# A change to a kernel

A Trainium2 kernel in Tile. Each change is traced through the code before it is run; then its result is given, and at the end why.

## The kernel

This version passes the check below. Parts that the changes do not touch are left out, as marked.

~~~python
import heapq
from collections import Counter
from contextlib import ExitStack, contextmanager
import numpy as np
import concourse.bass as bass
import concourse.tile as tile
from concourse import mybir
from concourse._compat import with_exitstack
from concourse.masks import make_identity
F32 = mybir.dt.float32
AF = mybir.ActivationFunctionType
ALU = mybir.AluOpType
AX = mybir.AxisListType
PSUM = bass.MemoryType.PSUM
DRAM = bass.MemoryType.DRAM
P = 128
B, C, L = 8, 384, 1024
KC = C // P
DI = 768
KD = DI // P
NS = 16
R = 24
# ... lines 23 to 28 stand in the diff
DQ = P // SQ
NQUAD = NS // SQ
NJ = DI // DQ
DP = 2 * DQ
NP = DI // DP
G = P // DQ
TG = T // G
POOL_TILES = True
NUM_GROUPS = 5
GS_B = B // NUM_GROUPS
NQ = NUM_GROUPS * GS_B
# ... lines 40 to 45 left out
MM = 0.86
# ... lines 47 to 59 left out
def c_act(n):
    return 0.25 + n * 0.00084
def c_dve(n):
    return 0.19 + n * 0.00102
# ... lines 64 to 67 left out
class Clock:
    WINDOW, LOW, HIGH = 3.413, 0.4, 0.82
    def __init__(self):
        self.window, self.busy, self.slow = 0, 0.0, True
    def run(self, now, cost):
        while cost > 0:
# ... lines 74 to 77 left out
            step = min(cost, MM / 2)
# ... lines 79 to 82 left out
class Ring:
    def __init__(self, make, bufs):
        self.make = make
        self.free = [0.0] * bufs
        self.made, self.taken = Counter(), Counter()
class Piece:
    def __init__(self, ring, lane, shape, name):
        self.ring, self.lane, self.shape, self.name = ring, lane, shape, name
        self.index, self.real = ring.made[lane], None
# ... lines 92 to 99 stand in the diff
        self.real, self.parts = real, {}
    def __getitem__(self, part):
        return self, part
class Op:
    __slots__ = (
        "engine", "cost", "emit", "prio", "slack", "table", "size",
        "wants", "next", "ready", "tiles", "others", "settle",
    )
class Plan:
    ENGINES = ("PE", "ACT", "DVE", "POOL", "SP")
    def __init__(self):
        self.ops = []
        self.prio = (0,)
# ... lines 113 to 117 left out
    def add(self, engine, cost, emit, r=(), w=(), claim=(), table=None, size=0, others=None):
        op = Op()
        op.engine, op.cost, op.emit, op.table = engine, cost, emit, table
        op.others, op.settle = others or {}, None
        op.size, op.prio = size, (*self.prio, len(self.ops))
        op.next, op.ready, op.tiles = [], 0.0, []
        op.slack = SLACK if self.prio[0] < 0 else 0.0
        deps = set()
        def parts_of(t):
            t, part = t if isinstance(t, tuple) else (t, None)
            if t not in op.tiles:
                op.tiles.append(t)
                if t.ring is not None:
                    t.left += 1
            if part is None:
                if None not in t.parts:
                    t.parts[None] = [None, []]
                return list(t.parts.values())
            if part not in t.parts:
                whole = t.parts.get(None)
                t.parts[part] = [whole[0], list(whole[1])] if whole else [None, []]
            return [t.parts[part]]
        for t in claim:
            t.left += 1
            op.tiles.append(t)
        for t in r:
            for p in parts_of(t):
                if p[0] is not None:
                    deps.add(p[0])
                p[1].append(op)
        for t in w:
            for p in parts_of(t):
                if p[0] is not None:
                    deps.add(p[0])
                deps.update(p[1])
                p[0], p[1] = op, []
        deps.discard(op)
        op.wants = len(deps)
        for d in deps:
            d.next.append(op)
        self.ops.append(op)
        return op
    def run(self):
# ... lines 161 to 165 left out
        table, dma_free, clock = None, 0.0, Clock()
# ... lines 167 to 208 left out
        while left:
# ... lines 210 to 253 left out
            if op.table is not None and op.table != table:
                cost += LOAD_TABLE
                table = op.table
# ... lines 257 to 266 left out
            for n in op.next:
# ... lines 268 to 270 left out
                ) + (DRAIN if e == "PE" != n.engine else 0.0))
# ... lines 272 to 275 left out
class Layer:
    def __init__(self, ctx, tc, a, out):
        self.tc, self.nc, self.a, self.out = tc, tc.nc, a, out
        self.plan = Plan()
        def pool(name, **kw):
            return ctx.enter_context(tc.tile_pool(name=name, bufs=1, **kw))
        self.const = pool("const")
        sbuf, psum, dram = pool("sbuf"), pool("psum", space=PSUM), pool("dram", space=DRAM)
        def ring(tag, bufs, where=sbuf):
            def make(shape, name):
# ... lines 286 to 299 stand in the diff
        }
        def handed(name, shape):
            return Fixed(dram.tile(shape, F32, name=name))
        self.dram = {}
        for b in range(B):
            self.dram["dt", b] = handed(f"dt_d{b}", [DI, L])
            self.dram["dtx", b] = handed(f"dtx_d{b}", [KC, P, 2 * L])
            for name in ("xc", "z", "yg"):
                self.dram[name, b] = handed(f"{name}_d{b}", [KD, 2, P, T])
            self.dram["rows", b] = handed(f"rows_d{b}", [2 * NS, L])
            if b < NQ:
                self.dram["mid", b] = handed(f"mid_d{b}", [C, L])
                self.dram["y1", b] = handed(f"y1_d{b}", [P, KH, L])
        self.bin = {
            "W1": handed("bin_w1", [KH, P, KC, P]), "W2": handed("bin_w2", [KC, P, KH, P]),
        }
        self.constants()
        first = psum.tile([P, T], F32, tag="y", name="first", bufs=1)
        self.nc.tensor.matmul(
            first, self.ones, self.one.to_broadcast([P, T]), start=True, stop=True
        )
        self.plan.spare = self.piece("mm", [P, T], "spare")
        self.plan.fill = lambda: self.nc.tensor.matmul(
            self.plan.spare.real[:, : 2 * P], self.ones,
            self.one.to_broadcast([P, 2 * P]), start=True, stop=True,
# ... lines 325 to 330 stand in the diff
        one, self.eps_m, self.eps_f = (small[:, i : i + 1] for i in range(3))
        for at, value in ((one, 1.0), (self.eps_m, E1 * E2), (self.eps_f, E_FFN)):
            nc.vector.memset(at, value)
        self.one, self.ones = one, one.to_broadcast([P, P])
        self.ident = ident = const.tile([P, P], F32, name="ident")
        make_identity(nc, ident)
        self.fold = const.tile([P, DQ], F32, name="fold")
        nc.vector.tensor_reduce(
            self.fold, ident.rearrange("p (d n) -> p d n", n=SQ), AX.X, ALU.add
        )
        self.join = const.tile([P, DP + 2 * NS], F32, name="join")
        nc.vector.memset(self.join, 0.0)
        for at, of, k in ((0, 0, R), (DQ, 0, R), (DP, DQ, 2 * NS)):
# ... lines 344 to 350 stand in the diff
            return v
        names = ("ln_w", "ln_b", "mlp_b2", "b2", "conv_b", "dt_proj_b", "D", "D_pair", "mlp_b1", "b1")
        sizes = [KC] * 4 + [KD] * 3 + [NP] + [KH] * 2
        vecs, at = vec("vecs", sum(sizes)), 0
        parts = {}
        for name, k in zip(names, sizes):
            parts[name], at = vecs[:, at : at + k], at + k
        self.ln_w, self.ln_b, self.mlp_b2, self.b2 = (parts[n] for n in names[:4])
        self.conv_b, self.dt_b, self.d_unit, self.d_pair = (parts[n] for n in names[4:8])
        self.mlp_b1, self.b1 = parts["mlp_b1"], parts["b1"]
        self.conv_w = const.tile([P, KD, 3], F32, name="conv_w")
        nc.scalar.dma_start(self.conv_w, a["conv_w"])
        self.a_neg = const.tile([P, NJ * NQUAD], F32, name="a_neg")
# ... lines 364 to 366 left out
    def load(self, to, view, src, r=(), size=0, cost=0.4):
        self.plan.add(
            "SP", cost, lambda: self.nc.sync.dma_start(view(to.real), src), r=r, w=[to],
            size=size,
        )
    def store(self, dst, frm, view, w, size, cost=0.4):
        t = frm[0] if isinstance(frm, tuple) else frm
        self.plan.add(
            "SP", cost, lambda: self.nc.sync.dma_start(dst, view(t.real)), r=[frm], w=w,
            size=size,
        )
    def rows_moved(self, t, parts, move, r, w):
        n = P // len(parts)
        for i, mem in enumerate(parts):
            self.plan.add(
                "SP", 0.35, lambda i=i, mem=mem: move(t.real[i * n : (i + 1) * n, :], mem),
                r=r, w=w(i), size=4 * n * T,
            )
    def weights(self, ring, k, src, r=()):
        w = self.piece(ring, [P, k, P], ring)
        self.load(w, lambda t: t, src, r=r, size=4 * P * k * P, cost=0.34)
        return w
    def matmuls(self, p, w, t, k0, n, start, stop, r, claim, w0=0):
# ... lines 390 to 396 stand in the diff
    def mm3(self, w, t, r, claim, name):
        p = self.piece("mm", [P, T], name)
        self.matmuls(p, w, t, 0, KC, True, True, r, claim)
        return p
    def act(self, out, in_, func, cost, r, w, table=None, **kw):
        self.plan.add(
            "ACT", cost,
            lambda: self.nc.scalar.activation(out(), in_(), func, **{
                k: v() if callable(v) else v for k, v in kw.items()
            }),
            r=r, w=w, table=table,
        )
    def affine(self, out, in_, r, w, bias=0.0, scale=1.0, n=T, pool=False):
        nc = self.nc
        plain = isinstance(bias, float) and isinstance(scale, float)
# ... lines 412 to 429 left out
    def norm(self, t, eps, scale):
        nc, add = self.nc, self.plan.add
# ... lines 432 to 443 left out
        def spread(src, name):
            p = self.piece("mm", [P, T], name)
            def emit():
                for g in range(G):
                    one = self.ident[:, g * DQ : g * DQ + 1].to_broadcast([P, P])
# ... lines 449 to 454 left out
        mean = self.piece("rstd", [P, TG], "mean")
        self.affine(lambda: mean.real, lambda: p_sum.real, [p_sum], [mean], scale=-1.0 / C, n=TG)
        p_mean = spread(mean, "p_mean")
        add("DVE", c_dve(KC * T), lambda: nc.vector.tensor_add(
            t.real, t.real, p_mean.real.unsqueeze(1).to_broadcast([P, KC, T])
        ), r=[p_mean], w=[t])
# ... lines 461 to 464 left out
        self.act(
            lambda: rstd.real, lambda: p_var.real, AF.Sqrt, c_act(TG), r=[p_var], w=[rstd],
            table="sqrt", bias=eps, scale=scale,
        )
        add("DVE", 0.93, lambda: nc.vector.reciprocal(rstd.real, rstd.real), w=[rstd])
        p_r = spread(rstd, "p_r")
        add("DVE", c_dve(KC * T), lambda: nc.vector.tensor_mul(
            t.real, t.real, p_r.real.unsqueeze(1).to_broadcast([P, KC, T])
        ), r=[p_r], w=[t])
    def s1(self, b):
        nc, a, add = self.nc, self.a, self.plan.add
        halo = self.piece("halo", [P, KD, 2], "halo")
        r_t, r_w, r_z, r_x = ("t_n", "w_b", "yg", "hid") if b == 1 else (
# ... lines 478 to 489 stand in the diff
            with self.plan.lane(14 if b == 1 else 4):
                self.load(t, lambda x: x, src, size=4 * P * KC * T)
                self.norm(t, self.eps_m, (1.0 + E2) / C)
                for k in range(KC):
                    self.affine(
                        lambda k=k: t.real[:, k, :], lambda k=k: t.real[:, k, :], [], [t[k]],
                        self.ln_b[:, k : k + 1], self.ln_w[:, k : k + 1], pool=True,
# ... lines 497 to 522 stand in the diff
                    self.affine(
                        lambda m=m: halo.real[:, m, :], lambda pm=pm: pm.real[:, T - 2 :], [pm],
                        [halo[m]], n=2,
                    )
# ... lines 527 to 550 stand in the diff
            def low(w=w, xc=xc, p_dbc=p_dbc):
                for k in range(KC):
# ... lines 553 to 559 stand in the diff
            self.affine(lambda dbc=dbc: dbc.real, lambda p_dbc=p_dbc: p_dbc.real, [p_dbc], [dbc])
            p_all = self.piece("mm", [P, T], "p_all")
            n_all = DP + 2 * NS
            add("PE", MM, lambda dbc=dbc, p_all=p_all: nc.tensor.matmul(
                p_all.real[:n_all, :], self.join, dbc.real, start=True, stop=True
            ), r=[dbc], w=[p_all])
            self.affine(
                lambda dbc=dbc: dbc.real[:n_all, :], lambda p_all=p_all: p_all.real[:n_all, :],
                [p_all], [dbc],
# ... lines 569 to 575 stand in the diff
                else:
                    w, before = self.weights(r_w, KC, a["dt_proj_w"][1]), w
                ws = [w, w] if k % KC != 2 else [before, w]
                pds = [self.piece("mm", [P, T], "p_dt") for _ in range(2)]
                def two(k=k, pds=pds, dbc=dbc, ws=ws):
                    for i in range(2):
                        rows = slice(i * DQ, (i + 1) * DQ)
                        nc.tensor.matmul(
# ... lines 584 to 617 stand in the diff
            self.scan(b, None, None)
    def scan(self, b, half, state):
        nc, add = self.nc, self.plan.add
        rows = self.dram["rows", b]
        both = range(2)
        halves = both if half is None else (half,)
        cols = slice(0, L) if half is None else HALVES[half]
        n = cols.stop - cols.start
        wide = L // n
        def load(to, view, src, r, size):
            self.plan.add("SP", 0.53, lambda: nc.sync.dma_start(view(), src), r=r, w=[to],
                          size=size)
        def quad_rows(i):
            r = self.piece(f"bc{i}", [P, n], f"bc{i}")
            src = rows.real[i * SQ : (i + 1) * SQ, cols].unsqueeze(0).to_broadcast([DQ, SQ, n])
            load(r, lambda: r.real, src, [rows[h] for h in halves], 4 * P * n)
            return r
        per_p = G // wide
        b_q, c_q = {}, {}
        for m in range(KC * per_p):
            p, r0 = m // per_p, m % per_p * wide
            py = self.piece("y", [P, T], "py")
            tiles = [[(2 * p + i, r0)] for i in both] if half is None else [
                [(2 * p + i, r0 + x) for i in both] for x in both]
            def rows_of(d, p=p, r0=r0):
                if half is None:
# ... lines 644 to 654 stand in the diff
            self.act(lambda py=py: py.real, lambda xr=xr: xr.real, AF.Identity, c_act(T),
                     r=[xr], w=[py], scale=skip[:, m : m + 1])
            dtxs = self.piece("dtx_r", [P, wide, n, 2], "dtx_r")
            d = self.dram["dtx", b]
            at = 2 * cols.start
            for x in range(wide):
                src = d.real[p, r0 + x :: G, at : at + 2 * n].unsqueeze(1)
                load(dtxs[x], lambda x=x, t=dtxs: t.real[:, x].rearrange("p n i -> p (n i)"),
                     src.to_broadcast([DQ, SQ, 2 * n]), [d[p, h] for h in halves], 8 * P * n)
            dts = []
            d = self.dram["dt", b]
            for groups in tiles:
                r = self.piece("dt_r", [P, wide, n], "dt_r")
# ... lines 668 to 680 stand in the diff
                )
                batch.append((q, u))
                if len(batch) < BATCH:
                    continue
                def sums(py=py, batch=batch):
                    for q, u in batch:
                        parts = [u.real[:, 0, h, i] for i in both for h in HALVES] if (
                            half is None) else [u.real[:, x, :, i] for i in both for x in both]
                        for g, hc in enumerate(parts):
                            nc.tensor.matmul(
                                py.real[g * DQ : (g + 1) * DQ, :], self.fold, hc,
                                start=False, stop=(q == NQUAD - 1), skip_group_check=True,
                            )
                with self.plan.lane(-1):
                    add("PE", SWITCH + BATCH * MM, sums, r=[u for _, u in batch], w=[py])
                batch = []
            zr = unit("z")
# ... lines 698 to 704 stand in the diff
                zr.real, py.real, zr.real
# ... lines 706 to 712 stand in the diff
        nc, add = self.nc, self.plan.add
        wide = len(cols[0])
        parts = [[u[0], u[1]]] if wide == 1 else [[u[0]], [u[1]]]
        def product(t, x, row):
            nc.gpsimd.tensor_mul(
                u.real[:, x], t.real[:, x], row.real.unsqueeze(2).to_broadcast([P, n, 2])
            )
        for x in range(wide):
            add("POOL", c_pair(2 * n), lambda x=x: product(dtxs, x, bq), r=[dtxs[x], bq],
                w=parts[x])
        for t, mine in enumerate(cols):
            da = self.piece("da", [P, wide, n], "da")
            dt_r = dts[t]
            for i, col in enumerate(mine):
                self.act(
# ... lines 728 to 730 left out
                    scale=self.a_neg[:, col : col + 1],
# ... lines 732 to 734 left out
            to = (lambda i: in_u(i)) if on_pool else (
# ... lines 736 to 749 left out
                    add("POOL", 0.2, lambda t=t, kept=kept: nc.gpsimd.tensor_copy(
                        kept(), u.real[:, t, n - 1, :]), r=[u[t]], w=keep)
# ... lines 752 to 765 left out
        if on_pool:
            for x in range(wide):
                add("POOL", c_pair(2 * n), lambda x=x: product(u, x, cq), r=[cq], w=parts[x])
    def s3(self, b):
        nc, a, add = self.nc, self.a, self.plan.add
        yg_d = self.dram["yg", b]
        for half, cols in enumerate(HALVES):
            t2 = self.piece("t_b", [P, KC, T], "t2")
            if b == B - 1:
                yg = self.last_yg[half]
                late = []
                for m in range(KC):
                    w = self.weights("w6_n" if m == KC - 1 else "w6", KD, a["out_proj_last"][m],
                                     r=[yg[KC]])
                    pm = self.piece("mm", [P, T], "p_out")
                    self.matmuls(pm, w, yg, 0, KD - 1, True, False,
# ... lines 782 to 792 stand in the diff
                    self.matmuls(pm, w, yg, KD - 1, 1, False, True, [yg[KD - 1]], [t2], KD - 1)
# ... lines 794 to 822 stand in the diff
                    )
                ), r=[po], w=[res])
                if b < NQ:
                    mid = self.dram["mid", b]
# ... lines 827 to 838 stand in the diff
        gs = n_out // NUM_GROUPS
        used = NUM_GROUPS * gs
        w_d = self.bin[name]
        src = self.a[name].rearrange("(k p) m -> p k m", p=P)
        by_columns = n_out > T
        pieces = [
            (slice(0, kt), slice(i, i + T)) if by_columns else
            (slice(i // T, i // T + KC * T // n_out), slice(0, n_out))
            for i in (range(0, n_out, T) if by_columns else range(0, kt * T, KC * T * T // n_out))
        ]
        def loaded(ks, ms):
# ... lines 850 to 856 stand in the diff
                pm = self.piece("mm", [P, ms.stop - ms.start], "p_sums")
            def total(ks=ks, w=w, pm=pm):
                for k in range(ks.start, ks.stop):
                    nc.tensor.matmul(
                        pm.real, self.ones, w.real[:, k - ks.start, :],
                        start=(k == 0), stop=(k == kt - 1),
# ... lines 863 to 878 stand in the diff
            def sign(w=w, m0=m0, n=n):
                for g in range(NUM_GROUPS):
                    lo, hi = max(g * gs - m0, 0), min((g + 1) * gs - m0, n)
                    if lo < hi:
                        wg = w.real[:, :, lo:hi]
                        nc.scalar.activation(wg, wg, AF.Sign, bias=mean.real[:, g : g + 1])
            add("ACT", c_act(KC * T) + 0.6, sign, r=[mean], w=[w])
            if m0 + n == used < n_out:
                add("POOL", 0.12, lambda w=w, n=n: nc.gpsimd.memset(w.real[:, :, n:], 0.0), w=[w])
            for m in range(ms.start // P, ms.stop // P):
                self.store(
                    w_d.real[m, :, ks, :], w,
                    lambda t, m=m, m0=m0: t[:, :, m * P - m0 : (m + 1) * P - m0],
                    [w_d[ks.start, m]], 4 * P * (ks.stop - ks.start) * P,
                )
    def quant_scale(self, mx, n):
        nc, add = self.nc, self.plan.add
# ... lines 896 to 898 left out
        add("DVE", 0.17, lambda: nc.vector.tensor_reduce(m1.real, mx.real, AX.X, ALU.max),
            r=[mx[k] for k in range(n)], w=[m1])
        self.act(lambda: diag.real, lambda: self.ident, AF.Identity, c_act(P), r=[m1], w=[diag],
                 scale=lambda: m1.real)
        add("PE", 0.25, lambda: nc.tensor.matmul(
            p_max.real, self.ones, diag.real, start=True, stop=True
        ), r=[diag], w=[p_max])
        def scale():
# ... lines 907 to 915 left out
    def clip(self, view, n, parts, q):
        self.plan.add("POOL", 0.13 + n * 0.0009, lambda: self.nc.gpsimd.tensor_scalar(
            view(), view(), q.real[:, 2:3], q.real[:, 1:2], ALU.min, ALU.max
        ), r=[q], w=parts)
    def ffn(self, b):
        nc, add = self.nc, self.plan.add
        y1_d, mid = self.dram["y1", b], self.dram["mid", b]
        mx = self.piece("small", [P, KH * 2], "mx1")
        tn = []
        for half, cols in enumerate(HALVES):
            t = self.piece("t_n", [P, KC, T], "tn")
            src = mid.real[:, cols].rearrange("(k p) l -> p k l", p=P)
            with self.plan.lane(6):
                self.load(t, lambda x: x, src, r=[mid[half, m] for m in range(KC)],
                          size=4 * P * KC * T)
                self.norm(t, self.eps_f, 1.0 / C)
            tn.append(t)
        w_d = self.bin["W1"]
        need = list(w_d.parts)
        for m in range(KH):
            w = self.weights("w_b", KC, w_d.real[m], r=[w_d[p] for p in need if p[1] == m])
            for h, cols in enumerate(HALVES):
                y = self.piece("res", [P, T], "y1")
                pm = self.mm3(w, tn[h], [tn[h]], [y], "p_y1")
                self.affine(
                    lambda y=y: y.real, lambda pm=pm: pm.real, [pm], [y], self.b1[:, m : m + 1]
                )
                k = 2 * m + h
                add("DVE", 0.67, lambda y=y, k=k: nc.vector.tensor_reduce(
                    mx.real[:, k : k + 1], y.real, AX.X, ALU.max, apply_absolute_value=True
                ), r=[y], w=[mx[k]])
                self.store(y1_d.real[:, m, cols], y, lambda t: t, [y1_d[h, m]], 4 * P * T)
        q1 = self.quant_scale(mx, KH * 2)
        mx2 = self.piece("small", [P, KC * 2], "mx2")
        w_d = self.bin["W2"]
# ... lines 951 to 973 stand in the diff
                    lambda m=m, yh=yh: yh.real[:, m, :], lambda pm=pm: pm.real, [pm], [yh[m]],
                    self.b2[:, m : m + 1],
                )
                k = 2 * m + h
                add("DVE", 0.67, lambda m=m, yh=yh, k=k: nc.vector.tensor_reduce(
                    mx2.real[:, k : k + 1], yh.real[:, m, :], AX.X, ALU.max,
                    apply_absolute_value=True,
                ), r=[yh[m]], w=[mx2[k]])
        q2 = self.quant_scale(mx2, KC * 2)
        for h, cols in enumerate(HALVES):
            yh = y2[h]
            parts = [yh[m] for m in range(KC)]
            self.act(lambda yh=yh: yh.real, lambda yh=yh: yh.real, AF.Identity, c_act(KC * T),
                     r=[q2], w=parts, scale=lambda: q2.real[:, 0:1])
            add("POOL", 0.13 + KC * T * 0.0009, lambda yh=yh: nc.gpsimd.tensor_scalar(
                yh.real, yh.real, Q_HI, Q_LO, ALU.min, ALU.max
            ), w=parts)
            for m in range(KC):
                rows = slice(m * P, (m + 1) * P)
                x1 = self.piece("res", [P, T], "x1")
                self.load(x1, lambda x: x, mid.real[rows, cols], r=[mid[h, m], q2],
                          size=4 * P * T)
                add("POOL", c_pool(T), lambda m=m, yh=yh, x1=x1: nc.gpsimd.tensor_add(
                    x1.real, x1.real, yh.real[:, m, :]
                ), r=[yh[m]], w=[x1])
                self.store(self.out[b][rows, cols], x1, lambda x: x, [], 4 * P * T)
    def write_down(self):
        plan = self.plan
# ... lines 1002 to 1036 left out
    rows = np.zeros((DP, DI), xw.dtype)
# ... lines 1038 to 1078 left out
~~~

## The check

Each version is built for the chip and then run in the instruction-level simulator with its race detector on. The run must end, and the outputs must be finite and agree with the reference within bounds. A version can fail by a data race, a semaphore race, a deadlock, NaN or inf, wrong values, a read of memory that it has not written, or a refusal by the build. The simulator fills memory that was never written with NaN and refuses most reads of bytes that still belong to an earlier tile. Tile gives a tile its slot at its first write; tiles of one tag take their slots in the order in which the code first writes them, while other ready work may be reordered; a deadlock over slots is found when the kernel is built.

## Change 1, to the kernel above

~~~diff
--- before.py
+++ after.py
@@ -23,6 +23,7 @@
 HID = 1536
 KH = HID // P
 HK = KH // 2
+PER = 2
 T = 512
 HALVES = [slice(0, T), slice(T, L)]
 SQ = 4
@@ -92,8 +93,17 @@
         ring.made[lane] += 1
         self.left, self.last = 0, 0.0
         self.parts = {}
+    def at(self, k):
+        return self.real[:, k, :]
     def __getitem__(self, part):
         return self, part
+class Split:
+    def __init__(self, make, n, per):
+        self.pieces, self.per = [make() for _ in range(n // per)], per
+    def at(self, k):
+        return self.pieces[k // self.per].real[:, k % self.per, :]
+    def __getitem__(self, k):
+        return self.pieces[k // self.per][k % self.per]
 class Fixed:
     ring = None
     def __init__(self, real):
@@ -286,14 +296,14 @@
                 return where.tile(shape, F32, tag=tag, name=name, bufs=bufs)
             return Ring(make, bufs)
         self.rings = {
-            "front": ring("front", 2), "t_f": ring("t_f", 2), "w_f": ring("w_f", 3),
+            "front": ring("front", 7), "t_f": ring("t_f", 2), "w_f": ring("w_f", 3),
             "dbc": ring("dbc", 1), "halo": ring("halo", 2),
-            "dt_r": ring("dt_r", 3), "dtx_r": ring("dtx_r", 2), "u": ring("u", 4),
+            "dt_r": ring("dt_r", 3), "dtx_r": ring("dtx_r", 2), "u": ring("u", 3),
             "xr": ring("xr", 1), "zr": ring("zr", 1), "state": ring("state", 1),
             **{f"bc{i}": ring(f"bc{i}", 1) for i in range(2 * NQUAD)},
             "da": ring("da", 2, psum), "y": ring("y", 1, psum),
-            "yg": ring("yg", 1), "hid": ring("hid", 2), "t_b": ring("t_b", 1), "w_b": ring("w_b", 3),
-            "w6": ring("w6", 2), "w6_n": ring("w6_n", 2), "res": ring("res", 2),
+            "yg": ring("yg", 3), "hid": ring("hid", 6), "t_b": ring("t_b", 1), "w_b": ring("w_b", 3),
+            "w6": ring("w6", 2), "w6_n": ring("w6_n", 2), "res": ring("res", 4),
             "t_n": ring("t_n", 2), "small": ring("small", 5),
             "mm": ring("mm", 3, psum), "sq": ring("sq", 1),
             "rstd": ring("rstd", 2),
@@ -325,6 +335,8 @@
         )
     def piece(self, ring, shape, name):
         return Piece(self.rings[ring], self.plan.prio[0], shape, name)
+    def split(self, ring, n, name):
+        return Split(lambda: self.piece(ring, [P, PER, T], name), n, PER)
     def constants(self):
         nc, a, const = self.nc, self.a, self.const
         small = const.tile([P, 3], F32, name="small")
@@ -344,7 +356,7 @@
             nc.vector.tensor_add(
                 self.join[:, at : at + k], ident[:, of : of + k], ident[:, DP + of : DP + of + k]
             )
-        self.edge = const.tile([P, KD, 2], F32, name="edge")
+        self.edge, self.edged = const.tile([P, KD, 3], F32, name="edge"), Fixed(None)
         def vec(name, k):
             v = const.tile([P, k], F32, name=f"v_{name}")
             nc.scalar.dma_start(v, a[name])
@@ -390,7 +402,7 @@
         def emit():
             for k in range(n):
                 self.nc.tensor.matmul(
-                    p.real, w.real[:, w0 + k, :], t.real[:, k0 + k, :],
+                    p.real, w.real[:, w0 + k, :], t.at(k0 + k),
                     start=start and k == 0, stop=stop and k == n - 1,
                 )
         self.plan.add("PE", n * MM, emit, r=[w, *r], w=[p], claim=claim)
@@ -478,12 +490,18 @@
             "t_f", "w_f", "front", "front")
         def by_pair(name, half, t):
             d = self.dram[name, b]
-            self.store(d.real[:, half].rearrange("k p l -> p k l"), t, lambda x: x, [d[half]],
-                       4 * P * KD * T)
-        def tiled(name, half, t):
-            d = self.dram[name, b]
-            to = d.real[:, HALVES[half]].rearrange("(k p) l -> p k l", p=P)
-            self.store(to, t, lambda x: x, [d[half]], 4 * P * KD * T)
+            for p, piece in enumerate(t.pieces):
+                to = d.real[p * PER : (p + 1) * PER, half].rearrange("k p l -> p k l")
+                self.plan.add(
+                    "SP", 0.4, lambda to=to, piece=piece: self.nc.sync.dma_start(to, piece.real),
+                    r=[piece[k] for k in range(PER)], w=[d[half, p]], size=4 * P * PER * T,
+                )
+        def in_place(t, func, table):
+            parts = [t[k] for k in range(KD)]
+            for p, piece in enumerate(t.pieces):
+                mine = parts[p * PER : (p + 1) * PER]
+                self.act(lambda piece=piece: piece.real, lambda piece=piece: piece.real, func,
+                         c_act(PER * T), r=parts if p == 0 else mine, w=mine, table=table)
         def normed(half):
             t = self.piece(r_t, [P, KC, T], "t")
             src = a["x"][b][:, HALVES[half]].rearrange("(k p) l -> p k l", p=P)
@@ -497,26 +515,24 @@
                     )
             return t
         def gate(half, t):
-            z = self.piece(r_z, [P, KD, T], "z")
+            z = self.split(r_z, KD, "z")
             for m in range(KD):
                 w = self.weights(r_w, KC, a["in_proj_w"][KD + m])
-                pm = self.mm3(w, t, [t[k] for k in range(KC)], [z], "p_z")
+                pm = self.mm3(w, t, [t[k] for k in range(KC)], [z.pieces[m // PER]], "p_z")
                 self.affine(
-                    lambda m=m, z=z: z.real[:, m, :], lambda pm=pm: pm.real, [pm], [z[m]]
-                )
-            all_z = [z[m] for m in range(KD)]
-            self.act(lambda z=z: z.real, lambda z=z: z.real, AF.Silu, c_act(KD * T),
-                     r=[], w=all_z, table="silu")
-            by_pair("z", half, z[0])
+                    lambda m=m, z=z: z.at(m), lambda pm=pm: pm.real, [pm], [z[m]]
+                )
+            in_place(z, AF.Silu, "silu")
+            by_pair("z", half, z)
         for half, cols in enumerate(HALVES):
             t = normed(half)
-            xc = self.piece(r_x, [P, KD, T], "xc")
+            xc = self.split(r_x, KD, "xc")
             for m in range(KD):
                 w = self.weights(r_w, KC, a["in_proj_w"][m])
-                pm = self.mm3(w, t, [t[k] for k in range(KC)], [xc], "p_in")
+                pm = self.mm3(w, t, [t[k] for k in range(KC)], [xc.pieces[m // PER]], "p_in")
                 tap = [self.conv_w[:, m, j : j + 1] for j in range(3)]
                 self.affine(
-                    lambda m=m, xc=xc: xc.real[:, m, :], lambda pm=pm: pm.real, [pm], [xc[m]],
+                    lambda m=m, xc=xc: xc.at(m), lambda pm=pm: pm.real, [pm], [xc[m]],
                     self.conv_b[:, m : m + 1], tap[2],
                 )
                 if half == 0:
@@ -527,24 +543,26 @@
                 for s in (1, 2):
                     add("DVE", c_dve(T) + 0.06, lambda m=m, xc=xc, pm=pm, s=s, tap=tap: (
                         nc.vector.scalar_tensor_tensor(
-                            xc.real[:, m, s:], pm.real[:, : T - s], tap[2 - s],
-                            xc.real[:, m, s:], ALU.mult, ALU.add,
+                            xc.at(m)[:, s:], pm.real[:, : T - s], tap[2 - s],
+                            xc.at(m)[:, s:], ALU.mult, ALU.add,
                         )
                     ), r=[pm], w=[xc[m]])
             if half:
-                def edge(xc=xc):
-                    tmp = self.edge
-                    for s in (1, 2):
-                        tp = tmp[:, :, :s]
-                        w = self.conv_w[:, :, 2 - s : 3 - s].to_broadcast([P, KD, s])
-                        nc.gpsimd.tensor_mul(tp, halo.real[:, :, 2 - s :], w)
-                        nc.gpsimd.tensor_add(xc.real[:, :, :s], xc.real[:, :, :s], tp)
-                add("POOL", 1.5, edge, r=[halo[m] for m in range(KD)],
-                    w=[xc[m] for m in range(KD)])
+                def edge():
+                    e, one = self.edge[:, :, :2], self.edge[:, :, 2:]
+                    w = self.conv_w
+                    nc.gpsimd.tensor_mul(e, halo.real, w[:, :, :1].to_broadcast([P, KD, 2]))
+                    nc.gpsimd.tensor_mul(one, halo.real[:, :, 1:], w[:, :, 1:2])
+                    nc.gpsimd.tensor_add(e[:, :, :1], e[:, :, :1], one)
+                add("POOL", 0.9, edge, r=[halo[m] for m in range(KD)], w=[self.edged])
+                for p, piece in enumerate(xc.pieces):
+                    add("POOL", 0.25, lambda p=p, piece=piece: nc.gpsimd.tensor_add(
+                        piece.real[:, :, :2], piece.real[:, :, :2],
+                        self.edge[:, p * PER : (p + 1) * PER, :2],
+                    ), r=[self.edged], w=[piece[k] for k in range(PER)])
             all_m = [xc[m] for m in range(KD)]
-            self.act(lambda xc=xc: xc.real, lambda xc=xc: xc.real, AF.Silu, c_act(KD * T),
-                     r=[], w=all_m, table="silu")
-            by_pair("xc", half, xc[0])
+            in_place(xc, AF.Silu, "silu")
+            by_pair("xc", half, xc)
             p_dbc = self.piece("mm", [P, T], "p_dbc")
             dbc = self.piece("dbc", [P, T], "dbc")
             w = self.weights(r_w, KC, a["x_proj_w"])
@@ -553,7 +571,7 @@
                     for i in range(2):
                         nc.tensor.matmul(
                             p_dbc.real[i * DP : (i + 1) * DP, :],
-                            w.real[:, k, i * DP : (i + 1) * DP], xc.real[:, i * KC + k, :],
+                            w.real[:, k, i * DP : (i + 1) * DP], xc.at(i * KC + k),
                             start=(k == 0), stop=(k == KC - 1),
                         )
             add("PE", 0.26 + KC * MM, low, r=[w, *all_m], w=[p_dbc], claim=[dbc])
@@ -569,7 +587,7 @@
             )
             d = self.dram["rows", b]
             self.store(d.real[:, cols], dbc, lambda x: x[DP:n_all, :], [d[half]], 4 * 2 * NS * T)
-            dt = self.piece(r_x, [P, KD, T], "dt")
+            dt = self.split(r_x, KD, "dt")
             for k in range(0, KD, 2):
                 if k % KC != 2:
                     w = self.weights(r_w, KC, a["dt_proj_w"][k // KC])
@@ -584,34 +602,35 @@
                             pds[i].real, ws[i].real[rows, (k + i) % KC, :], dbc.real[rows, :],
                             start=True, stop=True,
                         )
-                add("PE", MM + 0.2, two, r=[dbc, *dict.fromkeys(ws)], w=pds, claim=[dt])
+                add("PE", MM + 0.2, two, r=[dbc, *dict.fromkeys(ws)], w=pds, claim=[dt.pieces[k // PER]])
                 for i in range(2):
                     self.affine(
-                        lambda k=k + i, dt=dt: dt.real[:, k, :], lambda pd=pds[i]: pd.real,
+                        lambda k=k + i, dt=dt: dt.at(k), lambda pd=pds[i]: pd.real,
                         [pds[i]], [dt[k + i]], self.dt_b[:, k + i : k + i + 1],
                     )
-            self.act(lambda dt=dt: dt.real, lambda dt=dt: dt.real, AF.Softplus, c_act(KD * T),
-                     r=[], w=[dt[k] for k in range(KD)], table="softplus")
+            in_place(dt, AF.Softplus, "softplus")
             d = self.dram["dtx", b]
             for p in range(KC):
                 dtx = self.piece("sq", [P, T, 2], "dtx")
-                two = slice(2 * p, 2 * p + 2)
-                add("POOL", 2.35, lambda two=two, dtx=dtx, xc=xc, dt=dt: nc.gpsimd.tensor_mul(
-                    dtx.real.rearrange("p n i -> p i n"), xc.real[:, two, :], dt.real[:, two, :]
+                add("POOL", 2.35, lambda p=p, dtx=dtx, xc=xc, dt=dt: nc.gpsimd.tensor_mul(
+                    dtx.real.rearrange("p n i -> p i n"), xc.pieces[p].real, dt.pieces[p].real
                 ), r=[xc[2 * p], xc[2 * p + 1], dt[2 * p], dt[2 * p + 1]], w=[dtx])
                 self.store(d.real[p, :, half * L : (half + 1) * L], dtx,
                            lambda x: x.rearrange("p n i -> p (n i)"), [d[p, half]], 4 * P * L)
-            all_dt = [dt[k] for k in range(KD)]
             d = self.dram["dt", b]
-            self.plan.add("SP", 0.4, lambda d=d, dt=dt, cols=cols: nc.sync.dma_start(
-                d.real[:, cols].rearrange("(k p) l -> p k l", p=P), dt.real
-            ), r=all_dt, w=[d[half]], size=4 * P * KD * T)
+            for p, piece in enumerate(dt.pieces):
+                to = d.real[p * PER * P : (p + 1) * PER * P, cols]
+                self.plan.add(
+                    "SP", 0.4, lambda to=to, piece=piece: nc.sync.dma_start(
+                        to.rearrange("(k p) l -> p k l", p=P), piece.real
+                    ), r=[piece[k] for k in range(PER)], w=[d[half, p]], size=4 * P * PER * T,
+                )
             gate(half, t)
     def s2(self, b):
         if b in (0, B - 1):
             state = self.piece("state", [P, NJ * NQUAD], "state")
             if b == B - 1:
-                self.last_yg = [self.piece("front", [P, KD, T], "yg") for _ in range(2)]
+                self.last_yg = [self.split("front", KD, "yg") for _ in range(2)]
             for half in range(2):
                 self.scan(b, half, state)
         else:
@@ -644,11 +663,11 @@
                     all_rows, at = d.real.rearrange("k h p l -> (k h p) l"), 4 * p * P + r0
                     return [all_rows[at : at + G * P - G + 1 : G, :]]
                 return [d.real[2 * p + i, half, r0 + x :: G, :] for i in both for x in both]
-            def unit(name):
+            def unit(name, p=p):
                 r = self.piece(f"{name[0]}r", [P, T], f"{name[0]}r")
                 d = self.dram[name, b]
                 self.rows_moved(r, rows_of(d), lambda at, mem: nc.sync.dma_start(at, mem),
-                                r=[d[h] for h in halves], w=lambda i: [r[i]])
+                                r=[d[h, p] for h in halves], w=lambda i: [r[i]])
                 return r
             skip = self.d_pair if half is None else self.d_unit
             xr = unit("xc")
@@ -668,13 +687,13 @@
                 for i, (k, g) in enumerate(groups):
                     src = d.real[k * P + g : (k + 1) * P : G, cols].unsqueeze(1)
                     load(r[i], lambda i=i, r=r: r.real[:, i, :],
-                         src.to_broadcast([DQ, SQ, n]), [d[h] for h in halves], 4 * P * n)
+                         src.to_broadcast([DQ, SQ, n]), [d[h, p] for h in halves], 4 * P * n)
                 dts.append(r)
             batch = []
             for q in range(NQUAD):
                 if q not in b_q:
                     b_q[q], c_q[q] = quad_rows(q), quad_rows(NQUAD + q)
-                u = self.piece("u", [P, wide, n, 2], "u")
+                u = dtxs if q == NQUAD - 1 else self.piece("u", [P, wide, n, 2], "u")
                 self.scan_pair(
                     u, [[(k * G + g) * NQUAD + q for k, g in groups] for groups in tiles],
                     n, dts, dtxs, b_q[q], c_q[q], state, half, self.on_pool(q, m),
@@ -698,7 +717,7 @@
             if b == B - 1:
                 yg = self.last_yg[half]
                 add("DVE", c_dve(T), lambda m=m, py=py, zr=zr, yg=yg: nc.vector.tensor_mul(
-                    yg.real[:, m, :], py.real, zr.real
+                    yg.at(m), py.real, zr.real
                 ), r=[py, zr], w=[yg[m]])
                 continue
             add("DVE", c_dve(T), lambda py=py, zr=zr: nc.vector.tensor_mul(
@@ -706,7 +725,7 @@
             ), r=[py], w=[zr])
             d = self.dram["yg", b]
             self.rows_moved(zr, rows_of(d), lambda at, mem: nc.sync.dma_start(mem, at),
-                            r=[zr], w=lambda i, m=m: [d[h, m, i] for h in halves])
+                            r=[zr], w=lambda i, m=m, p=p: [d[h, p, m, i] for h in halves])
     def on_pool(self, q, m):
         return q % 2 == 0 or (q == 1 and m % 4 == 0)
     def scan_pair(self, u, cols, n, dts, dtxs, bq, cq, state, half, on_pool):
@@ -782,11 +801,16 @@
                                  [yg[k] for k in range(KD - 1)], [t2])
                     late.append((w, pm))
             else:
-                yg = self.piece("yg", [P, KD, T], "yg")
-                parts = [yg_d[half, m, i] for m in range(NP) for i in range(G)
-                         if (half, m, i) in yg_d.parts]
-                self.load(yg, lambda t: t, yg_d.real[:, half].rearrange("k p l -> p k l"),
-                          r=parts, size=4 * P * KD * T)
+                yg = self.split("yg", KD, "yg")
+                for p, piece in enumerate(yg.pieces):
+                    src = yg_d.real[p * PER : (p + 1) * PER, half].rearrange("k p l -> p k l")
+                    self.plan.add(
+                        "SP", 0.4, lambda piece=piece, src=src: nc.sync.dma_start(piece.real, src),
+                        r=[yg_d[part] for part in yg_d.parts if part is not None
+                           and part[:2] == (half, p)],
+                        w=[piece[k] for k in range(PER)], claim=yg.pieces[p:],
+                        size=4 * P * PER * T,
+                    )
             for m in range(KC):
                 if b == B - 1:
                     w, pm = late[m]
@@ -794,29 +818,25 @@
                 else:
                     w = self.weights("w6", KD, a["out_proj_w"][m])
                     pm = self.piece("mm", [P, T], "p_out")
-                    self.matmuls(pm, w, yg, 0, KD, True, True, [yg], [t2])
+                    self.matmuls(pm, w, yg, 0, KD, True, True, [yg[k] for k in range(KD)], [t2])
                 self.affine(
                     lambda m=m, t2=t2: t2.real[:, m, :], lambda pm=pm: pm.real, [pm], [t2[m]]
                 )
-            gs = [self.piece("hid", [P, HK, T], "g") for _ in range(2)]
+            g = self.split("hid", KH, "g")
             for h in range(KH):
-                g, k = gs[h // HK], h % HK
                 w = self.weights("w_b", KC, a["mlp_w1"][h])
-                pm = self.mm3(w, t2, [t2[m] for m in range(KC)], gs[h // HK :], "p_h")
+                pm = self.mm3(w, t2, [t2[m] for m in range(KC)], g.pieces[h // PER :], "p_h")
                 self.affine(
-                    lambda k=k, g=g: g.real[:, k, :], lambda pm=pm: pm.real, [pm], [g[k]],
+                    lambda h=h, g=g: g.at(h), lambda pm=pm: pm.real, [pm], [g[h]],
                     self.mlp_b1[:, h : h + 1],
                 )
-                if k == HK - 1:
-                    self.act(
-                        lambda g=g: g.real, lambda g=g: g.real, AF.Gelu, c_act(HK * T),
-                        r=[], w=[g[k] for k in range(HK)], table="gelu",
-                    )
+                if h % HK == HK - 1:
+                    self.gelu(g, h + 1 - HK)
             for m in range(KC):
                 rows = slice(m * P, (m + 1) * P)
                 res = self.piece("res", [P, T], "res")
-                self.load(res, lambda t: t, a["x"][b, rows, cols], r=[gs[1][0]], size=4 * P * T)
-                po = self.mlp_out(lambda i, m=m: a["mlp_w2"][m, i], "w6", gs, [res], "p_o")
+                self.load(res, lambda t: t, a["x"][b, rows, cols], r=[g[HK]], size=4 * P * T)
+                po = self.mlp_out(lambda i, m=m: a["mlp_w2"][m, i], "w6", g, [res], "p_o")
                 add("DVE", c_dve(T), lambda m=m, res=res, po=po: (
                     nc.vector.scalar_tensor_tensor(
                         res.real, po.real, self.mlp_b2[:, m : m + 1], res.real, ALU.add, ALU.add
@@ -827,12 +847,21 @@
                     self.store(mid.real[rows, cols], res, lambda t: t, [mid[half, m]], 4 * P * T)
                 else:
                     self.store(self.out[b, rows, cols], res, lambda t: t, [], 4 * P * T)
-    def mlp_out(self, src, ring, gs, claim, name, r=()):
+    def gelu(self, g, k0, r=(), **kw):
+        parts = [g[k] for k in range(k0, k0 + HK)]
+        for i in range(0, HK, PER):
+            piece = g.pieces[(k0 + i) // PER]
+            mine = parts[i : i + PER]
+            self.act(lambda piece=piece: piece.real, lambda piece=piece: piece.real, AF.Gelu,
+                     c_act(PER * T), r=[*r, *(parts if i == 0 else mine)], w=mine, table="gelu", **kw)
+    def mlp_out(self, src, ring, g, claim, name, r=()):
         po = self.piece("mm", [P, T], name)
-        for i, g in enumerate(gs):
+        for i in range(2):
             w = self.weights(ring, HK, src(i), r=r)
-            need = [g[k] for k in range(HK)]
-            self.matmuls(po, w, g, 0, HK, i == 0, i == 1, need, claim)
+            for k in range(0, HK, PER):
+                need = [g[i * HK + k + j] for j in range(PER)]
+                self.matmuls(po, w, g, i * HK + k, PER, i + k == 0, i * HK + k + PER == KH, need,
+                             claim, k)
         return po
     def binarise(self, name, kt, n_out):
         nc, add = self.nc, self.plan.add
@@ -850,7 +879,8 @@
             w = self.piece("t_b", [P, ks.stop - ks.start, ms.stop - ms.start], "w")
             self.load(w, lambda t: t, src[:, ks, ms], size=4 * P * KC * T)
             return w
-        sums = self.piece("yg", [P, n_out], "sums")
+        sums = self.piece("small", [P, NUM_GROUPS, 2], "sums")
+        add("DVE", 0.1, lambda: nc.vector.memset(sums.real, 0.0), w=[sums])
         for ks, ms in pieces:
             w = loaded(ks, ms)
             if ks.start == 0:
@@ -863,16 +893,20 @@
                     )
             add("PE", (ks.stop - ks.start) * MM, total, r=[w], w=[pm])
             if ks.stop == kt:
-                add("ACT", 0.59, lambda ms=ms, pm=pm: nc.scalar.copy(sums.real[:, ms], pm.real),
-                    r=[pm], w=[sums])
+                def by_group(ms=ms, pm=pm):
+                    for g in range(NUM_GROUPS):
+                        lo, hi = max(g * gs, ms.start), min((g + 1) * gs, ms.stop)
+                        if lo < hi:
+                            nc.vector.tensor_reduce(
+                                sums.real[:, g, int(lo > g * gs)].unsqueeze(1),
+                                pm.real[:, lo - ms.start : hi - ms.start], AX.X, ALU.add,
+                            )
+                add("DVE", 0.4 + c_dve(ms.stop - ms.start), by_group, r=[pm], w=[sums])
         mean = self.piece("small", [P, NUM_GROUPS], "mean")
         def means():
-            nc.vector.tensor_reduce(
-                mean.real, sums.real[:, :used].rearrange("p (g m) -> p g m", g=NUM_GROUPS),
-                AX.X, ALU.add,
-            )
+            nc.vector.tensor_reduce(mean.real, sums.real, AX.X, ALU.add)
             nc.vector.tensor_scalar_mul(mean.real, mean.real, -1.0 / (gs * kt * P))
-        add("DVE", c_dve(used) + 0.16, means, r=[sums], w=[mean])
+        add("DVE", 0.4, means, r=[sums], w=[mean])
         for ks, ms in pieces:
             w = loaded(ks, ms)
             m0, n = ms.start, min(ms.stop, used) - ms.start
@@ -951,23 +985,21 @@
         need = list(w_d.parts)
         y2 = []
         for h, cols in enumerate(HALVES):
-            gs = [self.piece("hid", [P, HK, T], "gf") for _ in range(2)]
-            for i, g in enumerate(gs):
-                parts = [g[k] for k in range(HK)]
-                add("SP", 0.45, lambda g=g, i=i, cols=cols: nc.sync.dma_start(
-                    g.real, y1_d.real[:, i * HK : (i + 1) * HK, cols]
-                ), r=[y1_d[k, m] for k in range(2) for m in range(KH)], w=parts,
-                    claim=gs[i:], size=4 * P * HK * T)
-                self.clip(lambda g=g: g.real, HK * T, parts, q1)
-                self.act(
-                    lambda g=g: g.real, lambda g=g: g.real, AF.Gelu, c_act(HK * T),
-                    r=[q1], w=parts, table="gelu", scale=lambda: q1.real[:, 0:1],
-                )
+            g = self.split("hid", KH, "gf")
+            for p, piece in enumerate(g.pieces):
+                parts = [piece[k] for k in range(PER)]
+                src = y1_d.real[:, p * PER : (p + 1) * PER, cols]
+                add("SP", 0.45, lambda piece=piece, src=src: nc.sync.dma_start(piece.real, src),
+                    r=[y1_d[h, p * PER + m] for m in range(PER)], w=parts,
+                    claim=g.pieces[p:], size=4 * P * PER * T)
+                self.clip(lambda piece=piece: piece.real, PER * T, parts, q1)
+            for k in (0, HK):
+                self.gelu(g, k, r=[q1], scale=lambda: q1.real[:, 0:1])
             yh = self.piece("t_n", [P, KC, T], "y2")
             y2.append(yh)
             for m in range(KC):
                 pm = self.mlp_out(
-                    lambda i, m=m: w_d.real[m][:, i * HK : (i + 1) * HK, :], "w6_n", gs, [yh], "p_y2",
+                    lambda i, m=m: w_d.real[m][:, i * HK : (i + 1) * HK, :], "w6_n", g, [yh], "p_y2",
                     r=[w_d[p] for p in need if p[1] == m],
                 )
                 self.affine(
~~~

### Trace

1. Hunks in order.
 - `PER = 2`, `Piece.at`, class `Split`: three [P,2,T] pieces replace a [P,6,T] tile, six replace two hidden halves.
 - Rings: front 2→7, u 4→3, yg 1→3, hid 2→6, res 2→4.
 - `edge` grows to [P,KD,3], with an `edged` token.
 - `matmuls` uses `t.at`.
 - s1: stores and activations per piece, DRAM keys `(half, p)`, a new edge formula.
 - scan: `unit` and dt loads use `d[h, p]`; the last quad has `u = dtxs`; yg keys become `(h, p, m, i)`.
 - s3: yg loads per piece, one `g` Split, `gelu`, and a new `mlp_out`.
 - binarise: `sums` [P,5,2] in ring small, reduced from PSUM by the Vector engine.
 - ffn: per-piece load and clip, then `gelu`.

2. Space. front goes from 2×12288 = 24576 to 7×4096 = 28672 (+4096). u goes from 32768 to 24576 (−8192). res goes from 4096 to 8192 (+4096). yg (12288) and hid (24576) keep their bytes. The edge tile adds 24 bytes before padding. `sums` has 10 floats, under the 24 of `mx1` that already sizes the tag. Net growth is some tens of bytes; the full total cannot be formed from the printed lines. PSUM rings are unchanged.

3. Split indexing. `at(5)` is pieces[2], row 1. `t[5]` is (pieces[2], 1). Writers through `xc[m]` and readers through `piece[k] for k in range(PER)` use the same keys 0 and 1. `dtx` for p multiplies `xc.pieces[p].real` by `dt.pieces[p].real`, both [P,2,T], rows 2p and 2p+1, as before.

4. `in_place`: does an activation cover a row not yet written? Piece 0 reads all six parts, so all six affines come first. Pieces 1 and 2 write parts whose reader list holds the piece 0 op, so they follow it. Both rows of each are in `mine`. Lambdas bind `piece`. No row is missed.

5. Edge arithmetic. Before: column 0 gained halo[1]·w1 + halo[0]·w0, and column 1 gained halo[1]·w0. Now `e = halo * w0`, `one = halo[1] * w1`, `e[:, :, :1] += one`. These are equal. `self.edged` is a Fixed with `ring = None`, which `parts_of` accepts. The three adds read it, and the next image's `edge` writes it, so it depends on those readers. All operands are SBUF fp32 on the Pool engine, and Tile adds its waits.

6. DRAM keys. z and xc: the store covers k = 2p, 2p+1 with `w=[d[half, p]]`. With half None, `rows_of` starts at row 4·p·128 of (k h p), which is k = 2p, and spans 509 rows, inside 2p and 2p+1. `unit` reads `d[h, p]` for both halves. dt: rows 256p..256p+255, with k in {2p, 2p+1}. yg: writers put `(h, p, m, i)` and the load filters `part[:2] == (half, p)`. With half None, m = 0..3 have p = 0 and m = 8..11 have p = 2, so each piece waits for the four m that fill it.

7. `u = dtxs` at q = 3. Could the Pool product overwrite dtxs before q = 0..2 have read it? Those reads are recorded on `dtxs[x]`. The q = 3 op has `w=parts[x]` with key x among them, so it depends on all of them. For wide = 1 key 1 is new and has no history, but the same op writes both keys. The multiplication is in place, element for element, at identical patterns. `sums` reads `u` whole, hence every part, and holds the buffer. `on_pool(3, m)` is false, so the Vector branch runs; its lines are partly left out, but its printed interface takes `u` only after the product. u with 3 slots even suffices for a batch of four: three plus dtxs.

8. `mlp_out`. HK = 6, so k = 0, 2, 4. i=0,k=0: start. i=0,k=4: g rows 4,5, weights w0=4. i=1,k=4: g rows 10,11, and 6+4+2 = 12 = KH gives stop. Every call writes `po`, so they chain. `po` has its own bank while live: the Trainium skill's PSUM page has the first matmul's flag clear the bits of its whole bank, and only one flag is raised here.

9. `gelu`: two groups of three pieces, each first op reading its group's six parts. In ffn, `r=[q1]` and `scale` pass through, and the clip precedes because it writes the parts. The y1 load for piece p reads keys `(h, 2p)` and `(h, 2p+1)`, exactly the rows and columns copied. The s3 residual load is gated by `g[6]`, which exists.

10. binarise. W1: gs = 307. Piece 0..512: g0 takes 0..307 slot 0, g1 takes 307..512 slot 0. Piece 512..1024: g1 from 512 > 307 takes slot 1, g2 slot 0, g3 921..1024 slot 0. The last: g3 from 1024 slot 1, g4 1228..1535 slot 0. W2: gs = 76, 384 columns in one slice, slot 0 only, evaluated after `ks.stop == 12`. Unused slots are zero by the memset, which wrote `sums` first. A [P,1] output from a [P,n] PSUM input is legal on the Vector engine: one PSUM input, output in SBUF. `means` reduces [P,5,2] to [P,5]. Only rounding can differ.

11. Slots and deadlock. In s1 xc (3) and dt (3) take 6 of 7 front slots; `z` follows when some free. For b = 1, hid has exactly 6 for xc and dt, and yg 3 for z. s3's first hidden matmul claims `g.pieces[0:]`, all six at once, so it does not hold part of the ring; ffn claims the same way; yg's load claims three. Partial holding remains in s1 and in `last_yg`: two yg pieces + xc 3 + dt 2 = 7 would block both if the scan of image 7's first half overlapped s1's second half. The previous 2 slots of whole tiles already allowed one held yg beside xc and dt, a milder form. The loop that orders images and assigns slots is left out. small: sums and mean add one live tile in a ring of five, with short lives.

12. Remaining reads. `yg[KC]` on a Split gives (pieces[1], 1), a valid part. `mm3` with Piece arguments has `at`. `last_yg` is written through `yg.at(m)` with `w=[yg[m]]` for m = 0..5 and read by the same keys.

13. Weighing. No wrong index, missing dependency or illegal operand was found. The riskiest new access is the in-place use of `dtxs`, closed by `w=parts[x]` depending on earlier `r=[dtxs[x], bq]`. What stays open is a slot stall in front, which needs an overlap that the printed lines do not show, and slight SBUF growth. The forecast is a pass.

Verdict before the run: it passes the check (chance of passing: 77 in 100).

### Result

The version passed the check.

## Why change 1 passed

A near version produced NaN or inf:

~~~text
NonfiniteError: yg_d0_70 has 131072 nan elements, 100%
~~~

From that version to this one:

~~~diff
--- before.py
+++ after.py
@@ -726,5 +726,5 @@
             d = self.dram["yg", b]
             self.rows_moved(zr, rows_of(d), lambda at, mem: nc.sync.dma_start(mem, at),
-                            r=[zr], w=lambda i, m=m: [d[h, m, i] for h in halves])
+                            r=[zr], w=lambda i, m=m, p=p: [d[h, p, m, i] for h in halves])
     def on_pool(self, q, m):
         return q % 2 == 0 or (q == 1 and m % 4 == 0)
@@ -808,5 +808,5 @@
                         "SP", 0.4, lambda piece=piece, src=src: nc.sync.dma_start(piece.real, src),
                         r=[yg_d[part] for part in yg_d.parts if part is not None
-                           and part[0] == half and part[1] // (NP // KC) == p],
+                           and part[:2] == (half, p)],
                         w=[piece[k] for k in range(PER)], claim=yg.pieces[p:],
                         size=4 * P * PER * T,
~~~

The easiest place to break was the link between the `yg` DRAM stores and the per-piece loads in `s3`. The plan derives data dependencies only from part keys, so a load that matches no key waits for no store. Image 0 is scanned by halves: `wide = L // n` is 2, `per_p = G // wide` is 2, and m runs 0..5 with p = m // 2. Middle images have `wide` 1, m 0..11 and p = m // 4. The passing lines store p in the key, `[d[h, p, m, i] for h in halves]`, and filter on `part[:2] == (half, p)`, so both layouts match.

The near version derived p in the reader: `part[1] // (NP // KC) == p`, that is m // 4. For image 0, piece 0 waits for m 0..3, piece 1 for m 4 and 5 instead of 2 and 3, and piece 2 for nothing. Its load can therefore be emitted before the stores. The message fits: `yg_d0_70` is image 0, and 131072 = 2·128·512 is exactly one piece, 100% NaN. That it is piece 2 is likely, since the message does not name the piece. The deciding rule comes from the code's own `parts_of`; NaN in unwritten memory comes from the stated check.

On a chip. No chip run of this version is shown, and a pass in the simulator leaves that open.

The trace in hindsight. The forecast was right. Step 6 decided it, by reading the filter `part[:2] == (half, p)` against the writer's keys, but only for half None. Its "so each piece waits for the four m that fill it" holds for that layout, but image 0 was not evaluated: there two m fill each piece (0,1; 2,3; 4,5), and this split case is where the near version failed. Step 5's "These are equal" holds only up to rounding, since column 0 now sums its two halo terms before adding them to xc. Step 11's "already allowed one held yg beside xc and dt" is false: that makes three whole tiles for two slots. Step 7's "batch of four" rests on `BATCH`, which is not printed, and its Vector branch on left-out lines. The pass settles, for this build, the doubts over a front stall and over SBUF space.

To carry over. When one whole-tile load is split into loads that pick their dependencies by a key filter, evaluate writer keys and filter for every loop layout, here the half scan with six m and the full scan with twelve, and look for a piece whose filter matches nothing or the wrong writers.
